# A change to a kernel

A Trainium2 kernel in Tile for eight cores. Each change is traced through the code before it is run; then its result is given, and at the end why.

## The inputs

From the reference program:

~~~python
kernel_name = 'mk_macaron_d1_jaxref_r8_2fffa6'
~~~

The reference program's inputs, by name, type and shape, before any split over the cores:

~~~text
L0_attn_hidden_states: bfloat16 [8, 256, 512]
L0_attn_Wq: bfloat16 [4096, 512]
L0_attn_Wk: bfloat16 [1024, 512]
L0_attn_Wv: bfloat16 [1024, 512]
L0_attn_Wo: bfloat16 [512, 4096]
L0_ffn_router_w: bfloat16 [512, 16]
L0_ffn_router_b: bfloat16 [16]
L0_ffn_router_bias: bfloat16 [16]
L0_ffn_ew1: bfloat16 [16, 512, 128]
L0_ffn_eb1: bfloat16 [16, 128]
L0_ffn_ew2: bfloat16 [16, 512, 128]
L0_ffn_eb2: bfloat16 [16, 128]
L0_ffn_ew3: bfloat16 [16, 128, 512]
L0_ffn_eb3: bfloat16 [16, 512]
L0_ffn_sw1: bfloat16 [512, 256]
L0_ffn_sb1: bfloat16 [256]
L0_ffn_sw2: bfloat16 [512, 256]
L0_ffn_sb2: bfloat16 [256]
L0_ffn_sw3: bfloat16 [256, 512]
L0_ffn_sb3: bfloat16 [512]
~~~

## The kernel

This version passes the check below.

~~~python
import numpy as np
import ml_dtypes
import concourse.tile as tile
import concourse.bass as bass
from concourse import mybir
BF = mybir.dt.bfloat16
F32 = mybir.dt.float32
U32 = mybir.dt.uint32
ACTF = mybir.ActivationFunctionType
ALU = mybir.AluOpType
AX = mybir.AxisListType
S, E, H, KV, D = 256, 512, 32, 8, 128
NE, INTER, SI = 16, 128, 256
SCALE = 1.0 / float(np.sqrt(D))
NEG = -1e30
def input_shard_spec():
    return {"L0_attn_hidden_states": (("core_a", "core_b", "hbm"), None, None)}
def kernel(tc, ins, outs):
    nc = tc.nc
    out = outs[0]
    x_in = ins["L0_attn_hidden_states"]
    I = lambda k: ins["L0_ffn_" + k][tuple(slice(None) for _ in ins["L0_ffn_" + k].shape)]
    Wq, Wk, Wv, Wo = (ins["L0_attn_W" + c] for c in "qkvo")
    inv = 1.0 / (10000.0 ** (np.arange(0, D, 2, dtype=np.float32) / D))
    ang = np.arange(S, dtype=np.float32)[None, :] * inv[:, None]
    ang = np.concatenate([ang, ang], 0)
    sgn = np.concatenate([np.ones((64, 1)), -np.ones((64, 1))], 0)
    tabs = np.stack([np.cos(ang), np.sin(ang) * sgn], 1).astype(ml_dtypes.bfloat16)
    tabs_d = nc.inline_tensor(tabs, name="rope_tabs")
    ii = np.arange(128)
    mA = np.where(ii[None, :] >= ii[:, None], 0.0, NEG)
    mB = np.where(ii[None, :] <= ii[:, None], 0.0, NEG)
    cst = np.concatenate([np.eye(128), np.tile(mA, 4), np.tile(mB, 4)], 1).astype(ml_dtypes.bfloat16)
    cst_d = nc.inline_tensor(cst, name="cst_tab")
    iota_d = nc.inline_tensor(np.tile(np.arange(16, dtype=np.float32)[None], (128, 1)), name="iota_tab")
    with (
        tc.sbuf_pool(name="w", bufs=1) as W,
        tc.sbuf_pool(name="a", bufs=1) as A,
        tc.sbuf_pool(name="t", bufs=2) as T,
        tc.psum_pool(name="ps", bufs=6) as PS,
        tc.psum_pool(name="acc", bufs=2) as PA,
    ):
        x = A.tile([128, 2, E], BF, name="x")
        nc.sync.dma_start(x[:], x_in[0].rearrange("(t p) e -> p t e", p=128))
        cs = W.tile([128, 128 + 1024], BF, name="cs")
        nc.scalar.dma_start(cs[:], cst_d[:])
        ident = cs[:, 0:128]
        mask = [cs[:, 128:640], cs[:, 640:1152]]
        iota = W.tile([128, 16], F32, name="iota")
        nc.scalar.dma_start(iota[:], iota_d[:])
        rw = W.tile([128, 4, NE], BF, name="rw")
        nc.scalar.dma_start(rw[:], I("router_w").rearrange("(p c) e -> p c e", c=4))
        rbb = W.tile([128, 2, NE], BF, name="rbb")
        nc.scalar.dma_start(rbb[:, 0, :], I("router_b")[None, :].broadcast_to([128, NE]))
        nc.scalar.dma_start(rbb[:, 1, :], I("router_bias")[None, :].broadcast_to([128, NE]))
        brow = W.tile([36, 128], BF, name="brow")
        nc.scalar.dma_start(brow[0:16, :], I("eb1"))
        nc.scalar.dma_start(brow[16:32, :], I("eb2"))
        nc.scalar.dma_start(brow[32:34, :], I("sb1").rearrange("(a b) -> a b", b=128))
        nc.scalar.dma_start(brow[34:36, :], I("sb2").rearrange("(a b) -> a b", b=128))
        b3 = W.tile([17, E], BF, name="b3")
        nc.scalar.dma_start(b3[0:16, :], I("eb3"))
        nc.scalar.dma_start(b3[16:17, :], I("sb3")[None, :])
        sw1 = W.tile([128, 4, SI], BF, name="sw1")
        sw2 = W.tile([128, 4, SI], BF, name="sw2")
        sw3 = W.tile([128, 2, E], BF, name="sw3")
        nc.sync.dma_start(sw1[:], I("sw1").rearrange("(p c) i -> p c i", c=4))
        nc.sync.dma_start(sw2[:], I("sw2").rearrange("(p c) i -> p c i", c=4))
        nc.sync.dma_start(sw3[:], I("sw3").rearrange("(k p) e -> p k e", p=128))
        ew1, ew2, ew3 = [], [], []
        for e in range(NE):
            for lst, nm, src in ((ew1, "ew1", I("ew1")), (ew2, "ew2", I("ew2"))):
                t = W.tile([128, 4, INTER], BF, name=f"{nm}_{e}")
                nc.sync.dma_start(t[:], src[e].rearrange("(p c) i -> p c i", c=4))
                lst.append(t)
            t = W.tile([128, E], BF, name=f"ew3_{e}")
            nc.sync.dma_start(t[:], I("ew3")[e])
            ew3.append(t)
        tabs_t = W.tile([128, 2, S], BF, name="tabs")
        nc.scalar.dma_start(tabs_t[:], tabs_d[:])
        WkT = W.tile([128, 4, KV * D], BF, name="WkT")
        WvT = W.tile([128, 4, KV * D], BF, name="WvT")
        WqT = [W.tile([128, 4, 4 * D], BF, name=f"WqT{g}", tag=f"WqT{g}") for g in range(KV)]
        WoT = [W.tile([128, 4, E], BF, name=f"WoT{g}", tag=f"WoT{g}" if g < 4 else f"WqT{g - 4}") for g in range(KV)]
        nc.sync.dma_start_transpose(WkT[:], Wk[:, :])
        nc.sync.dma_start_transpose(WvT[:], Wv[:, :])
        for g in range(KV):
            nc.sync.dma_start_transpose(WqT[g][:], Wq[g * 512:(g + 1) * 512, :])
        for g in range(KV):
            nc.sync.dma_start_transpose(WoT[g][:], Wo[:, g * 512:(g + 1) * 512])
        mhalf = W.tile([128, 1], F32, name="mhalf")
        nc.vector.memset(mhalf[:], -0.5)
        def psum(shape, dt, name):
            return PS.tile(shape, dt, name=name, tag="ps")
        bT_ps = psum([128, 36], BF, "bT_ps")
        nc.tensor.transpose(bT_ps[:], brow[:], ident[0:36, 0:36])
        bT = W.tile([128, 36], F32, name="bT")
        nc.vector.tensor_copy(bT[:], bT_ps[:])
        def layernorm_T(src, t, strided, dst):
            st = T.tile([128, 6], F32, name="st")
            nc.vector.bn_stats(st[:], src)
            mv = T.tile([128, 2], F32, name="mv")
            nc.vector.bn_aggr(mv[:], st[:])
            rstd = T.tile([128, 1], F32, name="rstd")
            ve = T.tile([128, 1], F32, name="ve")
            nc.vector.tensor_scalar(ve[:], mv[:, 1:2], 1e-5, None, ALU.add)
            nc.gpsimd.tensor_tensor(rstd[:], ve[:], mhalf[:], ALU.pow)
            xn = T.tile([128, E], BF, name="xn")
            nc.vector.tensor_scalar(xn[:], src, mv[:, 0:1], rstd[:], ALU.subtract, ALU.mult)
            tp = psum([128, 4, 128], BF, "tp")
            for c in range(4):
                if strided:
                    src_c = xn[:].rearrange("p (q c) -> p c q", c=4)[:, c, :]
                else:
                    src_c = xn[:, c * 128:(c + 1) * 128]
                nc.tensor.transpose(tp[:, c, :], src_c, ident)
            nc.vector.tensor_copy(dst[:, :, t * 128:(t + 1) * 128], tp[:])
        def ffn(xs, tag, finish):
            xT = A.tile([128, 4, S], BF, name="xT_" + tag)
            gT = A.tile([17, S], BF, name="gT_" + tag)
            G = A.tile([128, NE, S], BF, name="G_" + tag, tag="G")
            acc = []
            for t in range(2):
                layernorm_T(xs[t], t, True, xT)
                lg = psum([128, NE], F32, "lg")
                for c in range(4):
                    nc.tensor.matmul(lg[:], lhsT=xT[:, c, t * 128:(t + 1) * 128], rhs=rw[:, c, :],
                                     start=(c == 0), stop=(c == 3))
                l = T.tile([128, NE], F32, name="l")
                nc.vector.tensor_tensor(l[:], lg[:], rbb[:, 0, :], ALU.add)
                nm = T.tile([128, 1], F32, name="nm")
                nc.vector.tensor_reduce(nm[:], l[:], axis=AX.X, op=ALU.max, negate=True)
                ex = T.tile([128, NE], F32, name="ex")
                sm = T.tile([128, 1], F32, name="sm")
                nc.scalar.activation(ex[:], l[:], ACTF.Exp, bias=nm[:], accum_out=sm[:])
                rs = T.tile([128, 1], F32, name="rs")
                nc.vector.reciprocal(rs[:], sm[:])
                sc = T.tile([128, NE], F32, name="sc")
                nc.vector.scalar_tensor_tensor(sc[:], ex[:], rs[:], rbb[:, 1, :], ALU.mult, ALU.add)
                m8 = T.tile([128, 8], F32, name="m8")
                i8 = T.tile([128, 8], U32, name="i8")
                nc.vector.max_with_indices(m8[:], i8[:], sc[:])
                i8f = T.tile([128, 8], F32, name="i8f")
                nc.vector.tensor_copy(i8f[:], i8[:])
                ga = T.tile([128, NE], F32, name="ga")
                nc.vector.tensor_scalar(ga[:], iota[:], i8f[:, 0:1], m8[:, 0:1], ALU.is_equal, ALU.mult)
                gb = T.tile([128, NE], F32, name="gb")
                nc.vector.tensor_scalar(gb[:], iota[:], i8f[:, 1:2], m8[:, 1:2], ALU.is_equal, ALU.mult)
                gate = T.tile([128, 17], BF, name="gate")
                nc.vector.memset(gate[:, 16:17], 1.0)
                nc.vector.tensor_tensor(gate[:, 0:16], ga[:], gb[:], ALU.add)
                gps = psum([17, 128], BF, "gps")
                nc.tensor.transpose(gps[:], gate[:], ident)
                nc.vector.tensor_copy(gT[:, t * 128:(t + 1) * 128], gps[:])
                a = PA.tile([128, E], F32, name="acc", tag="acc")
                acc.append(a)
                nc.tensor.matmul(a[:], lhsT=gT[:, t * 128:(t + 1) * 128], rhs=b3[:], start=True, stop=False)
            for e2 in range(0, NE, 2):
                gp = psum([128, 2, S], F32, "gp")
                for j in range(2):
                    e = e2 + j
                    nc.tensor.matmul(gp[:, j, :], lhsT=ident[0:17, e:e + 1].broadcast_to([17, 128]), rhs=gT[:],
                                     start=True, stop=True)
                nc.scalar.copy(G[:, e2:e2 + 2, :], gp[:])
            def branch(w1, w2, b1c, b2c, w3, g, last):
                h1 = psum([128, S], F32, "h1")
                h2 = psum([128, S], F32, "h2")
                for c in range(4):
                    nc.tensor.matmul(h1[:], lhsT=w1[:, c, :], rhs=xT[:, c, :], start=(c == 0), stop=(c == 3))
                for c in range(4):
                    nc.tensor.matmul(h2[:], lhsT=w2[:, c, :], rhs=xT[:, c, :], start=(c == 0), stop=(c == 3))
                s1 = T.tile([128, S], BF, name="s1")
                nc.scalar.activation(s1[:], h1[:], ACTF.Silu, bias=bT[:, b1c:b1c + 1])
                if g is not None:
                    s2 = T.tile([128, S], BF, name="s2")
                    nc.gpsimd.tensor_tensor(s2[:], s1[:], g, ALU.mult)
                    s1 = s2
                hh = T.tile([128, S], BF, name="hh")
                nc.vector.scalar_tensor_tensor(hh[:], h2[:], bT[:, b2c:b2c + 1], s1[:], ALU.add, ALU.mult)
                for t in range(2):
                    nc.tensor.matmul(acc[t][:], lhsT=hh[:, t * 128:(t + 1) * 128], rhs=w3, start=False, stop=last)
            for k in range(2):
                branch(sw1[:, :, k * 128:(k + 1) * 128], sw2[:, :, k * 128:(k + 1) * 128], 32 + k, 34 + k,
                       sw3[:, k, :], None, False)
            for e in range(NE):
                branch(ew1[e][:], ew2[e][:], e, 16 + e, ew3[e][:], G[:, e, :], e == NE - 1)
            for t in range(2):
                finish(t, acc[t])
        x2 = [A.tile([128, E], F32, name=f"x2_{t}") for t in range(2)]
        def fin1(t, a):
            nc.vector.scalar_tensor_tensor(x2[t][:], a[:], 0.5, x[:, t, :], ALU.mult, ALU.add)
        ffn([x[:, 0, :], x[:, 1, :]], "f1", fin1)
        xaT = A.tile([128, 4, S], BF, name="xaT")
        for t in range(2):
            layernorm_T(x2[t][:], t, False, xaT)
        cosb = tabs_t[:, 0:1, :].broadcast_to([128, 2, S])
        sinb = tabs_t[:, 1:2, :].broadcast_to([128, 2, S])
        def proj_rope(w, dst):
            pq = psum([128, 2, S], F32, "pq")
            for j in range(2):
                for c in range(4):
                    nc.tensor.matmul(pq[:, j, :], lhsT=w[:, c, j * 128:(j + 1) * 128], rhs=xaT[:, c, :],
                                     start=(c == 0), stop=(c == 3))
            raw = T.tile([128, 2, S], BF, name="raw", bufs=3)
            nc.scalar.copy(raw[:], pq[:])
            qc = T.tile([128, 2, S], BF, name="qc", bufs=3)
            nc.vector.tensor_tensor(qc[:], raw[:], cosb, ALU.mult)
            qs = T.tile([128, 2, S], BF, name="qs", bufs=3)
            nc.vector.tensor_tensor(qs[0:64], raw[64:128], sinb[64:128], ALU.mult)
            nc.vector.tensor_tensor(qs[64:128], raw[0:64], sinb[0:64], ALU.mult)
            nc.gpsimd.tensor_tensor(dst, qc[:], qs[:], ALU.add)
        kT = A.tile([128, KV, S], BF, name="kT")
        for g2 in range(0, KV, 2):
            proj_rope(WkT[:, :, g2 * 128:(g2 + 2) * 128], kT[:, g2:g2 + 2, :])
        v = A.tile([128, 2, KV * D], BF, name="v")
        for t in range(2):
            for n in range(2):
                pv = psum([128, 512], F32, "pv")
                for c in range(4):
                    nc.tensor.matmul(pv[:], lhsT=xaT[:, c, t * 128:(t + 1) * 128], rhs=WvT[:, c, n * 512:(n + 1) * 512],
                                     start=(c == 0), stop=(c == 3))
                nc.vector.tensor_copy(v[:, t, n * 512:(n + 1) * 512], pv[:])
        oacc = [PA.tile([128, E], F32, name="oacc", tag="acc") for _ in range(2)]
        for g in range(KV):
            qT = T.tile([128, 4, S], BF, name="qT", bufs=3)
            for h2 in range(0, 4, 2):
                proj_rope(WqT[g][:, :, h2 * 128:(h2 + 2) * 128], qT[:, h2:h2 + 2, :])
            for b in range(2):
                qs_, ks_ = b * 128, (1 - b) * 128
                sp = psum([128, 4, 128], F32, "sp")
                for h in range(4):
                    nc.tensor.matmul(sp[:, h, :], lhsT=qT[:, h, qs_:qs_ + 128], rhs=kT[:, g, ks_:ks_ + 128],
                                     start=True, stop=False, skip_group_check=True)
                nc.tensor.matmul(sp[:].rearrange("p h q -> p (h q)"), lhsT=ident, rhs=mask[b], start=False, stop=True, skip_group_check=True)
                mx = T.tile([128, 4], F32, name="mx", bufs=4)
                nc.vector.tensor_reduce(mx[:], sp[:], axis=AX.X, op=ALU.max)
                nmx = T.tile([128, 4], F32, name="nmx", bufs=4)
                nc.vector.tensor_scalar(nmx[:], mx[:], -SCALE, None, ALU.mult)
                p = T.tile([128, 4, 128], BF, name="p", bufs=4)
                sums = T.tile([128, 4], F32, name="sums", bufs=4)
                for h in range(4):
                    nc.scalar.activation(p[:, h, :], sp[:, h, :], ACTF.Exp, bias=nmx[:, h:h + 1], scale=SCALE,
                                         accum_out=sums[:, h:h + 1])
                rec = T.tile([128, 4], F32, name="rec", bufs=4)
                nc.vector.reciprocal(rec[:], sums[:])
                pn = T.tile([128, 4, 128], BF, name="pn", bufs=4)
                for h in range(4):
                    nc.gpsimd.tensor_scalar(pn[:, h, :], p[:, h, :], rec[:, h:h + 1], None, ALU.mult)
                pT_ps = psum([128, 4, 128], BF, "pT_ps")
                for h in range(4):
                    nc.tensor.transpose(pT_ps[:, h, :], pn[:, h, :], ident)
                pT = T.tile([128, 512], BF, name="pT", bufs=3)
                nc.scalar.copy(pT[:], pT_ps[:].rearrange("p h q -> p (h q)"))
                av = psum([128, 4, 128], F32, "av")
                nc.tensor.matmul(av[:].rearrange("p h q -> p (h q)"), lhsT=v[:, 1 - b, g * 128:(g + 1) * 128], rhs=pT[:], start=True, stop=True)
                aT = T.tile([128, 4, 128], BF, name="aT", bufs=3)
                nc.vector.tensor_copy(aT[:], av[:])
                for h in range(4):
                    nc.tensor.matmul(oacc[b][:], lhsT=aT[:, h, :], rhs=WoT[g][:, h, :],
                                     start=(g == 0 and h == 0), stop=(g == KV - 1 and h == 3))
        x3 = [A.tile([128, E], F32, name=f"x3_{t}") for t in range(2)]
        for t in range(2):
            nc.vector.tensor_tensor(x3[t][:], oacc[t][:], x2[t][:], ALU.add)
        mine = A.tile([128, 2, E], BF, name="mine")
        every = A.tile([128, 8, 2 * E], BF, name="every", tag="G")
        def fin2(t, a):
            nc.vector.scalar_tensor_tensor(mine[:, t, :], a[:], 0.5, x3[t][:], ALU.mult, ALU.add)
        ffn([x3[0][:], x3[1][:]], "f2", fin2)
        with tc.collective(replica_groups=[list(range(8))], shared_outs=[every[:]], sems=1) as cc:
            (recv,) = cc.sems
            cc.remote_dma_broadcast_einops(every[:], mine[:].rearrange("p t e -> p (t e)"), remote_sem=recv,
                                           repeat="R p f -> S p R f")
            cc.wait_inc(recv, 16, acquire=[every[:]])
        for r in range(8):
            nc.sync.dma_start(out[r].rearrange("(t p) e -> p t e", p=128),
                              every[:, r, :].rearrange("p (t e) -> p t e", t=2))
~~~

## The check

Each version is built for the chip and then run in the instruction-level simulator with its race detector on. The run must end, and the outputs must be finite and agree with the reference within bounds. A version can fail by a data race, a semaphore race, a deadlock, NaN or inf, wrong values, a read of memory that it has not written, or a refusal by the build. The simulator fills memory that was never written with NaN and refuses most reads of bytes that still belong to an earlier tile. Tile gives a tile its slot at its first write; tiles of one tag take their slots in the order in which the code first writes them, while other ready work may be reordered; a deadlock over slots is found when the kernel is built.

## Change 1, to the kernel above

~~~diff
--- before.py
+++ after.py
@@ -6,20 +6,27 @@
 BF = mybir.dt.bfloat16
 F32 = mybir.dt.float32
 U32 = mybir.dt.uint32
+I32 = mybir.dt.int32
 ACTF = mybir.ActivationFunctionType
 ALU = mybir.AluOpType
 AX = mybir.AxisListType
+ET = mybir.EngineType
 S, E, H, KV, D = 256, 512, 32, 8, 128
 NE, INTER, SI = 16, 128, 256
+NS = 4
 SCALE = 1.0 / float(np.sqrt(D))
 NEG = -1e30
+WHY = "an index that max_index found in a row of 16"
+WHYN = "a count of 16 flags"
 def input_shard_spec():
     return {"L0_attn_hidden_states": (("core_a", "core_b", "hbm"), None, None)}
 def kernel(tc, ins, outs):
     nc = tc.nc
     out = outs[0]
     x_in = ins["L0_attn_hidden_states"]
-    I = lambda k: ins["L0_ffn_" + k][tuple(slice(None) for _ in ins["L0_ffn_" + k].shape)]
+    def I(k):
+        h = ins["L0_ffn_" + k]
+        return h[tuple(slice(None) for _ in h.shape)]
     Wq, Wk, Wv, Wo = (ins["L0_attn_W" + c] for c in "qkvo")
     inv = 1.0 / (10000.0 ** (np.arange(0, D, 2, dtype=np.float32) / D))
     ang = np.arange(S, dtype=np.float32)[None, :] * inv[:, None]
@@ -30,169 +37,254 @@
     ii = np.arange(128)
     mA = np.where(ii[None, :] >= ii[:, None], 0.0, NEG)
     mB = np.where(ii[None, :] <= ii[:, None], 0.0, NEG)
-    cst = np.concatenate([np.eye(128), np.tile(mA, 4), np.tile(mB, 4)], 1).astype(ml_dtypes.bfloat16)
+    cst = np.concatenate([np.eye(128), np.ones((128, 16)), np.tile(mA, 4), np.tile(mB, 4)], 1).astype(ml_dtypes.bfloat16)
     cst_d = nc.inline_tensor(cst, name="cst_tab")
-    iota_d = nc.inline_tensor(np.tile(np.arange(16, dtype=np.float32)[None], (128, 1)), name="iota_tab")
+    io = np.concatenate([np.tile(np.arange(16, dtype=np.float32)[None], (128, 1)),
+                         np.arange(128, dtype=np.float32)[:, None], np.full((128, 1), -0.5, np.float32)], 1)
+    io_d = nc.inline_tensor(np.ascontiguousarray(io), name="io_tab")
     with (
         tc.sbuf_pool(name="w", bufs=1) as W,
         tc.sbuf_pool(name="a", bufs=1) as A,
         tc.sbuf_pool(name="t", bufs=2) as T,
-        tc.psum_pool(name="ps", bufs=6) as PS,
+        tc.psum_pool(name="ps", bufs=4) as PS,
+        tc.psum_pool(name="tp", bufs=2) as PT,
         tc.psum_pool(name="acc", bufs=2) as PA,
     ):
-        x = A.tile([128, 2, E], BF, name="x")
-        nc.sync.dma_start(x[:], x_in[0].rearrange("(t p) e -> p t e", p=128))
-        cs = W.tile([128, 128 + 1024], BF, name="cs")
-        nc.scalar.dma_start(cs[:], cst_d[:])
-        ident = cs[:, 0:128]
-        mask = [cs[:, 128:640], cs[:, 640:1152]]
-        iota = W.tile([128, 16], F32, name="iota")
-        nc.scalar.dma_start(iota[:], iota_d[:])
+        x = [A.tile([128, E], BF, name=f"x{t}") for t in range(2)]
+        for t in range(2):
+            nc.sync.dma_start(x[t][:], x_in[0, t * 128:(t + 1) * 128, :])
+        iot = W.tile([128, 18], F32, name="iot")
+        nc.scalar.dma_start(iot[:], io_d[:])
+        iota, iotap, mhalf = iot[:, 0:16], iot[0:16, 16:17], iot[:, 17:18]
+        cs = W.tile([128, 144 + 1024], BF, name="cs")
+        nc.scalar.dma_start(cs[:, 0:144], cst_d[:, 0:144])
+        ident, ones = cs[:, 0:128], cs[:, 128:144]
+        mask = [cs[:, 144:656], cs[:, 656:1168]]
         rw = W.tile([128, 4, NE], BF, name="rw")
         nc.scalar.dma_start(rw[:], I("router_w").rearrange("(p c) e -> p c e", c=4))
         rbb = W.tile([128, 2, NE], BF, name="rbb")
         nc.scalar.dma_start(rbb[:, 0, :], I("router_b")[None, :].broadcast_to([128, NE]))
         nc.scalar.dma_start(rbb[:, 1, :], I("router_bias")[None, :].broadcast_to([128, NE]))
-        brow = W.tile([36, 128], BF, name="brow")
-        nc.scalar.dma_start(brow[0:16, :], I("eb1"))
-        nc.scalar.dma_start(brow[16:32, :], I("eb2"))
-        nc.scalar.dma_start(brow[32:34, :], I("sb1").rearrange("(a b) -> a b", b=128))
-        nc.scalar.dma_start(brow[34:36, :], I("sb2").rearrange("(a b) -> a b", b=128))
+        eb = W.tile([16, 2, 128], BF, name="eb")
+        nc.gpsimd.dma_start(eb[:, 0, :], I("eb1"))
+        nc.gpsimd.dma_start(eb[:, 1, :], I("eb2"))
+        sb = W.tile([2, 2, 128], BF, name="sb")
+        nc.gpsimd.dma_start(sb[:, 0, :], I("sb1").rearrange("(a b) -> a b", b=128))
+        nc.gpsimd.dma_start(sb[:, 1, :], I("sb2").rearrange("(a b) -> a b", b=128))
         b3 = W.tile([17, E], BF, name="b3")
-        nc.scalar.dma_start(b3[0:16, :], I("eb3"))
-        nc.scalar.dma_start(b3[16:17, :], I("sb3")[None, :])
+        nc.gpsimd.dma_start(b3[0:16, :], I("eb3"))
+        nc.gpsimd.dma_start(b3[16:17, :], I("sb3")[None, :])
         sw1 = W.tile([128, 4, SI], BF, name="sw1")
         sw2 = W.tile([128, 4, SI], BF, name="sw2")
         sw3 = W.tile([128, 2, E], BF, name="sw3")
         nc.sync.dma_start(sw1[:], I("sw1").rearrange("(p c) i -> p c i", c=4))
         nc.sync.dma_start(sw2[:], I("sw2").rearrange("(p c) i -> p c i", c=4))
         nc.sync.dma_start(sw3[:], I("sw3").rearrange("(k p) e -> p k e", p=128))
-        ew1, ew2, ew3 = [], [], []
-        for e in range(NE):
-            for lst, nm, src in ((ew1, "ew1", I("ew1")), (ew2, "ew2", I("ew2"))):
-                t = W.tile([128, 4, INTER], BF, name=f"{nm}_{e}")
-                nc.sync.dma_start(t[:], src[e].rearrange("(p c) i -> p c i", c=4))
-                lst.append(t)
-            t = W.tile([128, E], BF, name=f"ew3_{e}")
-            nc.sync.dma_start(t[:], I("ew3")[e])
-            ew3.append(t)
+        nc.scalar.dma_start(cs[:, 144:], cst_d[:, 144:])
         tabs_t = W.tile([128, 2, S], BF, name="tabs")
         nc.scalar.dma_start(tabs_t[:], tabs_d[:])
+        WvT = W.tile([128, 4, KV * D], BF, name="WvT")
         WkT = W.tile([128, 4, KV * D], BF, name="WkT")
-        WvT = W.tile([128, 4, KV * D], BF, name="WvT")
         WqT = [W.tile([128, 4, 4 * D], BF, name=f"WqT{g}", tag=f"WqT{g}") for g in range(KV)]
-        WoT = [W.tile([128, 4, E], BF, name=f"WoT{g}", tag=f"WoT{g}" if g < 4 else f"WqT{g - 4}") for g in range(KV)]
+        WoT = [W.tile([128, 4, E], BF, name=f"WoT{g}") for g in range(KV)]
+        nc.sync.dma_start_transpose(WvT[:], Wv[:, :])
         nc.sync.dma_start_transpose(WkT[:], Wk[:, :])
-        nc.sync.dma_start_transpose(WvT[:], Wv[:, :])
-        for g in range(KV):
-            nc.sync.dma_start_transpose(WqT[g][:], Wq[g * 512:(g + 1) * 512, :])
-        for g in range(KV):
-            nc.sync.dma_start_transpose(WoT[g][:], Wo[:, g * 512:(g + 1) * 512])
-        mhalf = W.tile([128, 1], F32, name="mhalf")
-        nc.vector.memset(mhalf[:], -0.5)
+        for g in range(KV + 3):
+            if g < KV:
+                nc.sync.dma_start_transpose(WqT[g][:], Wq[g * 512:(g + 1) * 512, :])
+            if g >= 3:
+                nc.sync.dma_start_transpose(WoT[g - 3][:], Wo[:, (g - 3) * 512:(g - 2) * 512])
         def psum(shape, dt, name):
             return PS.tile(shape, dt, name=name, tag="ps")
-        bT_ps = psum([128, 36], BF, "bT_ps")
-        nc.tensor.transpose(bT_ps[:], brow[:], ident[0:36, 0:36])
-        bT = W.tile([128, 36], F32, name="bT")
-        nc.vector.tensor_copy(bT[:], bT_ps[:])
-        def layernorm_T(src, t, strided, dst):
+        sb_ps = psum([128, 4], F32, "sb_ps")
+        for j in range(2):
+            nc.tensor.matmul(sb_ps[:, 2 * j:2 * j + 2], lhsT=sb[:, j, :], rhs=ident[0:2, 0:2], start=True, stop=True)
+        sbT = W.tile([128, 4], F32, name="sbT")
+        nc.vector.tensor_copy(sbT[:], sb_ps[:])
+        def layernorm_T(src, strided, dst):
             st = T.tile([128, 6], F32, name="st")
             nc.vector.bn_stats(st[:], src)
             mv = T.tile([128, 2], F32, name="mv")
             nc.vector.bn_aggr(mv[:], st[:])
-            rstd = T.tile([128, 1], F32, name="rstd")
             ve = T.tile([128, 1], F32, name="ve")
             nc.vector.tensor_scalar(ve[:], mv[:, 1:2], 1e-5, None, ALU.add)
-            nc.gpsimd.tensor_tensor(rstd[:], ve[:], mhalf[:], ALU.pow)
+            rstd = T.tile([128, 1], F32, name="rstd")
+            nc.gpsimd.tensor_tensor(rstd[:], ve[:], mhalf, ALU.pow)
             xn = T.tile([128, E], BF, name="xn")
             nc.vector.tensor_scalar(xn[:], src, mv[:, 0:1], rstd[:], ALU.subtract, ALU.mult)
-            tp = psum([128, 4, 128], BF, "tp")
+            tp = PT.tile([128, 4, 128], BF, name="tpx", tag="tp")
             for c in range(4):
-                if strided:
-                    src_c = xn[:].rearrange("p (q c) -> p c q", c=4)[:, c, :]
-                else:
-                    src_c = xn[:, c * 128:(c + 1) * 128]
+                src_c = xn[:].rearrange("p (q c) -> p c q", c=4)[:, c, :] if strided else xn[:, c * 128:(c + 1) * 128]
                 nc.tensor.transpose(tp[:, c, :], src_c, ident)
-            nc.vector.tensor_copy(dst[:, :, t * 128:(t + 1) * 128], tp[:])
-        def ffn(xs, tag, finish):
-            xT = A.tile([128, 4, S], BF, name="xT_" + tag)
-            gT = A.tile([17, S], BF, name="gT_" + tag)
-            G = A.tile([128, NE, S], BF, name="G_" + tag, tag="G")
-            acc = []
-            for t in range(2):
-                layernorm_T(xs[t], t, True, xT)
-                lg = psum([128, NE], F32, "lg")
+            nc.vector.tensor_copy(dst, tp[:])
+        class FFN:
+            def __init__(self, srcs, tag, slot_tags):
+                self.nt, self.tag = len(srcs), tag
+                self.n = n = 128 * self.nt
+                self.slot_tags = slot_tags
+                self.xT = A.tile([128, 4, n], BF, name="xT_" + tag)
+                self.gT = A.tile([17, n], BF, name="gT_" + tag)
+                self.acc = [None] * self.nt
+                cn = None
+                gates = []
+                for t, src in enumerate(srcs):
+                    layernorm_T(src, True, self.xT[:, :, t * 128:(t + 1) * 128])
+                    lg = psum([128, NE], F32, "lg")
+                    for c in range(4):
+                        nc.tensor.matmul(lg[:], lhsT=self.xT[:, c, t * 128:(t + 1) * 128], rhs=rw[:, c, :],
+                                         start=(c == 0), stop=(c == 3))
+                    l = T.tile([128, NE], F32, name="l")
+                    nc.vector.tensor_tensor(l[:], lg[:], rbb[:, 0, :], ALU.add)
+                    nm = T.tile([128, 1], F32, name="nm")
+                    nc.vector.tensor_reduce(nm[:], l[:], axis=AX.X, op=ALU.max, negate=True)
+                    ex = T.tile([128, NE], F32, name="ex")
+                    sm = T.tile([128, 1], F32, name="sm")
+                    nc.scalar.activation(ex[:], l[:], ACTF.Exp, bias=nm[:], accum_out=sm[:])
+                    rs = T.tile([128, 1], F32, name="rs")
+                    nc.vector.reciprocal(rs[:], sm[:])
+                    sc = T.tile([128, NE], F32, name="sc")
+                    nc.vector.scalar_tensor_tensor(sc[:], ex[:], rs[:], rbb[:, 1, :], ALU.mult, ALU.add)
+                    m8 = T.tile([128, 8], F32, name="m8")
+                    i8 = T.tile([128, 8], U32, name="i8")
+                    nc.vector.max_with_indices(m8[:], i8[:], sc[:])
+                    i8f = T.tile([128, 2], F32, name="i8f")
+                    nc.vector.tensor_copy(i8f[:], i8[:, 0:2])
+                    ga = T.tile([128, NE], F32, name="ga")
+                    nc.vector.tensor_scalar(ga[:], iota, i8f[:, 0:1], m8[:, 0:1], ALU.is_equal, ALU.mult)
+                    gb = T.tile([128, NE], F32, name="gb")
+                    nc.vector.tensor_scalar(gb[:], iota, i8f[:, 1:2], m8[:, 1:2], ALU.is_equal, ALU.mult)
+                    gate = T.tile([128, 17], BF, name="gate")
+                    nc.gpsimd.memset(gate[:, 16:17], 1.0)
+                    nc.vector.tensor_tensor(gate[:, 0:16], ga[:], gb[:], ALU.add)
+                    nz = T.tile([128, NE], BF, name="nz")
+                    nc.vector.tensor_scalar(nz[:], gate[:, 0:16], 0.0, None, ALU.not_equal)
+                    gates.append((gate, nz))
+                cn = psum([16, NE], F32, "cn")
+                for t in range(self.nt):
+                    nc.tensor.matmul(cn[:], lhsT=ones, rhs=gates[t][1][:], start=(t == 0), stop=(t == self.nt - 1))
+                key = T.tile([16, NE], F32, name="key")
+                nc.vector.scalar_tensor_tensor(key[:], cn[:], 32.0, iota[0:16, :], ALU.mult, ALU.add)
+                idx = A.tile([16, 16], U32, name="idx_" + tag)
+                k8 = T.tile([16, 8], F32, name="k8")
+                nc.vector.max_with_indices(k8[:], idx[:, 0:8], key[:])
+                self.idx = idx
+                self.regs = {}
+                idf = T.tile([16, 16], F32, name="idf")
+                nc.vector.tensor_copy(idf[:, 0:8], idx[:, 0:8])
+                self.P = A.tile([16, 16], BF, name="P_" + tag)
+                nc.vector.tensor_scalar(self.P[:, 0:8], idf[:, 0:8], iotap, None, ALU.is_equal)
+                key2 = T.tile([16, NE], F32, name="key2")
+                nc.vector.match_replace(key2[:], k8[:], key[:], -1.0)
+                k8b = T.tile([16, 8], F32, name="k8b")
+                nc.vector.max_with_indices(k8b[:], idx[:, 8:16], key2[:])
+                nc.vector.tensor_copy(idf[:, 8:16], idx[:, 8:16])
+                nc.vector.tensor_scalar(self.P[:, 8:16], idf[:, 8:16], iotap, None, ALU.is_equal)
+                self.nf = T.tile([16, NE], F32, name="nf")
+                nact = T.tile([16, 1], F32, name="nact")
+                nc.vector.tensor_scalar(self.nf[:], key[:], 31.5, 0.0, ALU.is_gt, ALU.add, accum_out=nact[:])
+                self.ni = A.tile([16, 1], I32, name="ni_" + tag)
+                nc.vector.tensor_copy(self.ni[:], nact[:])
+                for t in range(self.nt):
+                    gps = PT.tile([17, 128], BF, name="gps", tag="tp")
+                    nc.tensor.transpose(gps[:], gates[t][0][:], ident)
+                    nc.vector.tensor_copy(self.gT[:, t * 128:(t + 1) * 128], gps[:])
+                self.G = A.tile([128, NE, n], BF, name="G_" + tag, tag="G")
+                bps = psum([128, 2, 16], F32, "bps")
+                for j in range(2):
+                    nc.tensor.matmul(bps[:, j, :], lhsT=eb[:, j, :], rhs=self.P[:], start=True, stop=True)
+                self.bT = A.tile([128, 2, 16], F32, name="bT_" + tag)
+                nc.vector.tensor_copy(self.bT[:], bps[:])
+                self.w = {}
+            def load_regs(self, s0, n):
+                _, vals = nc.values_load_multi_w_load_instructions(
+                    self.idx[0:1, s0:s0 + n], engines=[ET.Activation, ET.Pool], min_val=0, max_val=NE - 1,
+                    skip_runtime_bounds_check_because=WHY)
+                for j, v in enumerate(vals):
+                    self.regs[s0 + j] = v
+            def load(self, s):
+                e = self.regs[s]
+                pool, tg = self.slot_tags[s]
+                w = pool.tile([128, 3, E], BF, name=f"slot{s}_{self.tag}", tag=tg)
+                for j, (nm, eng) in enumerate((("ew1", nc.scalar), ("ew2", nc.gpsimd))):
+                    eng.dma_start(w[:, j, :].rearrange("p (c i) -> p c i", c=4),
+                                  I(nm)[bass.ds(e, 1)].rearrange("o (p c) i -> p (o c) i", c=4))
+                nc.gpsimd.dma_start(w[:, 2, :], I("ew3")[bass.ds(e, 1)].rearrange("o p e -> p (o e)"))
+                self.w[s] = w
+            def gates(self, s0, ns):
+                n = self.n
+                per = 512 // n
+                for s in range(s0, s0 + ns, per):
+                    gp = psum([128, per, n], F32, "gp")
+                    for j in range(per):
+                        nc.tensor.matmul(gp[:, j, :], lhsT=self.P[:, s + j:s + j + 1].broadcast_to([16, 128]),
+                                         rhs=self.gT[0:16, :], start=True, stop=True)
+                    nc.scalar.copy(self.G[:, s:s + per, :], gp[:])
+            def branch(self, w1, w2, b1, b2, w3, g, first=False):
+                n = self.n
+                hp = psum([128, 2, n], F32, "hp")
+                for j, w in enumerate((w1, w2)):
+                    for c in range(4):
+                        nc.tensor.matmul(hp[:, j, :], lhsT=w(c), rhs=self.xT[:, c, :], start=(c == 0), stop=(c == 3))
+                s1 = T.tile([128, n], BF, name="s1")
+                nc.scalar.activation(s1[:], hp[:, 0, :], ACTF.Silu, bias=b1)
+                hh = T.tile([128, n], BF, name="hh")
+                nc.vector.scalar_tensor_tensor(hh[:], hp[:, 1, :], b2, s1[:], ALU.add, ALU.mult)
+                if g is not None:
+                    hg = T.tile([128, n], BF, name="hg")
+                    nc.vector.tensor_tensor(hg[:], hh[:], g, ALU.mult)
+                    hh = hg
+                for t in range(self.nt):
+                    nc.tensor.matmul(self.acc[t][:], lhsT=hh[:, t * 128:(t + 1) * 128], rhs=w3, start=first, stop=False)
+            def shared(self):
+                for t in range(self.nt):
+                    self.acc[t] = PA.tile([128, E], F32, name="facc", tag="acc")
+                for k in range(2):
+                    self.branch(lambda c: sw1[:, c, k * 128:(k + 1) * 128], lambda c: sw2[:, c, k * 128:(k + 1) * 128],
+                                sbT[:, k:k + 1], sbT[:, 2 + k:3 + k], sw3[:, k, :], None, first=(k == 0))
+            def slot(self, s):
+                w = self.w[s]
+                self.branch(lambda c: w[:, 0, c * 128:(c + 1) * 128], lambda c: w[:, 1, c * 128:(c + 1) * 128],
+                            self.bT[:, 0, s:s + 1], self.bT[:, 1, s:s + 1], w[:, 2, :], self.G[:, s, :])
+            def rest(self):
+                n_act = nc.values_load(self.ni[0:1, 0:1], min_val=0, max_val=NE, skip_runtime_bounds_check_because=WHYN)
+                def level(s0, ends):
+                    with tc.If(n_act > s0):
+                        s1 = ends[0]
+                        self.load_regs(s0, s1 - s0)
+                        for s in range(s0, s1):
+                            self.load(s)
+                        self.gates(s0, s1 - s0)
+                        for s in range(s0, s1):
+                            self.slot(s)
+                        if len(ends) > 1:
+                            level(s1, ends[1:])
+                level(NS, [6, 8, 16])
+            def finish(self, res, dst):
+                for t in range(self.nt):
+                    nc.tensor.matmul(self.acc[t][:], lhsT=self.gT[:, t * 128:(t + 1) * 128], rhs=b3[:], start=False, stop=True)
+                    nc.vector.scalar_tensor_tensor(dst[t], self.acc[t][:], 0.5, res[t], ALU.mult, ALU.add)
+        x2 = [A.tile([128, E], F32, name=f"x2_{t}") for t in range(2)]
+        f1 = FFN([x[0][:], x[1][:]], "f1", [(W, f"sl{s}") for s in range(8)] + [(W, f"sl{s}") for s in range(8)])
+        f1.load_regs(0, NS)
+        for s in range(NS):
+            f1.load(s)
+        f1.shared()
+        f1.gates(0, NS)
+        for s in range(NS):
+            f1.slot(s)
+        f1.rest()
+        f1.finish([x[0][:], x[1][:]], [x2[0][:], x2[1][:]])
+        xaT = A.tile([128, 4, S], BF, name="xaT")
+        v = A.tile([128, 2, KV * D], BF, name="v")
+        for t in range(2):
+            layernorm_T(x2[t][:], False, xaT[:, :, t * 128:(t + 1) * 128])
+        for t in range(2):
+            for n in range(2):
+                pv = psum([128, 512], F32, "pv")
                 for c in range(4):
-                    nc.tensor.matmul(lg[:], lhsT=xT[:, c, t * 128:(t + 1) * 128], rhs=rw[:, c, :],
+                    nc.tensor.matmul(pv[:], lhsT=xaT[:, c, t * 128:(t + 1) * 128], rhs=WvT[:, c, n * 512:(n + 1) * 512],
                                      start=(c == 0), stop=(c == 3))
-                l = T.tile([128, NE], F32, name="l")
-                nc.vector.tensor_tensor(l[:], lg[:], rbb[:, 0, :], ALU.add)
-                nm = T.tile([128, 1], F32, name="nm")
-                nc.vector.tensor_reduce(nm[:], l[:], axis=AX.X, op=ALU.max, negate=True)
-                ex = T.tile([128, NE], F32, name="ex")
-                sm = T.tile([128, 1], F32, name="sm")
-                nc.scalar.activation(ex[:], l[:], ACTF.Exp, bias=nm[:], accum_out=sm[:])
-                rs = T.tile([128, 1], F32, name="rs")
-                nc.vector.reciprocal(rs[:], sm[:])
-                sc = T.tile([128, NE], F32, name="sc")
-                nc.vector.scalar_tensor_tensor(sc[:], ex[:], rs[:], rbb[:, 1, :], ALU.mult, ALU.add)
-                m8 = T.tile([128, 8], F32, name="m8")
-                i8 = T.tile([128, 8], U32, name="i8")
-                nc.vector.max_with_indices(m8[:], i8[:], sc[:])
-                i8f = T.tile([128, 8], F32, name="i8f")
-                nc.vector.tensor_copy(i8f[:], i8[:])
-                ga = T.tile([128, NE], F32, name="ga")
-                nc.vector.tensor_scalar(ga[:], iota[:], i8f[:, 0:1], m8[:, 0:1], ALU.is_equal, ALU.mult)
-                gb = T.tile([128, NE], F32, name="gb")
-                nc.vector.tensor_scalar(gb[:], iota[:], i8f[:, 1:2], m8[:, 1:2], ALU.is_equal, ALU.mult)
-                gate = T.tile([128, 17], BF, name="gate")
-                nc.vector.memset(gate[:, 16:17], 1.0)
-                nc.vector.tensor_tensor(gate[:, 0:16], ga[:], gb[:], ALU.add)
-                gps = psum([17, 128], BF, "gps")
-                nc.tensor.transpose(gps[:], gate[:], ident)
-                nc.vector.tensor_copy(gT[:, t * 128:(t + 1) * 128], gps[:])
-                a = PA.tile([128, E], F32, name="acc", tag="acc")
-                acc.append(a)
-                nc.tensor.matmul(a[:], lhsT=gT[:, t * 128:(t + 1) * 128], rhs=b3[:], start=True, stop=False)
-            for e2 in range(0, NE, 2):
-                gp = psum([128, 2, S], F32, "gp")
-                for j in range(2):
-                    e = e2 + j
-                    nc.tensor.matmul(gp[:, j, :], lhsT=ident[0:17, e:e + 1].broadcast_to([17, 128]), rhs=gT[:],
-                                     start=True, stop=True)
-                nc.scalar.copy(G[:, e2:e2 + 2, :], gp[:])
-            def branch(w1, w2, b1c, b2c, w3, g, last):
-                h1 = psum([128, S], F32, "h1")
-                h2 = psum([128, S], F32, "h2")
-                for c in range(4):
-                    nc.tensor.matmul(h1[:], lhsT=w1[:, c, :], rhs=xT[:, c, :], start=(c == 0), stop=(c == 3))
-                for c in range(4):
-                    nc.tensor.matmul(h2[:], lhsT=w2[:, c, :], rhs=xT[:, c, :], start=(c == 0), stop=(c == 3))
-                s1 = T.tile([128, S], BF, name="s1")
-                nc.scalar.activation(s1[:], h1[:], ACTF.Silu, bias=bT[:, b1c:b1c + 1])
-                if g is not None:
-                    s2 = T.tile([128, S], BF, name="s2")
-                    nc.gpsimd.tensor_tensor(s2[:], s1[:], g, ALU.mult)
-                    s1 = s2
-                hh = T.tile([128, S], BF, name="hh")
-                nc.vector.scalar_tensor_tensor(hh[:], h2[:], bT[:, b2c:b2c + 1], s1[:], ALU.add, ALU.mult)
-                for t in range(2):
-                    nc.tensor.matmul(acc[t][:], lhsT=hh[:, t * 128:(t + 1) * 128], rhs=w3, start=False, stop=last)
-            for k in range(2):
-                branch(sw1[:, :, k * 128:(k + 1) * 128], sw2[:, :, k * 128:(k + 1) * 128], 32 + k, 34 + k,
-                       sw3[:, k, :], None, False)
-            for e in range(NE):
-                branch(ew1[e][:], ew2[e][:], e, 16 + e, ew3[e][:], G[:, e, :], e == NE - 1)
-            for t in range(2):
-                finish(t, acc[t])
-        x2 = [A.tile([128, E], F32, name=f"x2_{t}") for t in range(2)]
-        def fin1(t, a):
-            nc.vector.scalar_tensor_tensor(x2[t][:], a[:], 0.5, x[:, t, :], ALU.mult, ALU.add)
-        ffn([x[:, 0, :], x[:, 1, :]], "f1", fin1)
-        xaT = A.tile([128, 4, S], BF, name="xaT")
-        for t in range(2):
-            layernorm_T(x2[t][:], t, False, xaT)
+                nc.scalar.copy(v[:, t, n * 512:(n + 1) * 512], pv[:])
         cosb = tabs_t[:, 0:1, :].broadcast_to([128, 2, S])
         sinb = tabs_t[:, 1:2, :].broadcast_to([128, 2, S])
         def proj_rope(w, dst):
@@ -204,7 +296,7 @@
             raw = T.tile([128, 2, S], BF, name="raw", bufs=3)
             nc.scalar.copy(raw[:], pq[:])
             qc = T.tile([128, 2, S], BF, name="qc", bufs=3)
-            nc.vector.tensor_tensor(qc[:], raw[:], cosb, ALU.mult)
+            nc.gpsimd.tensor_tensor(qc[:], raw[:], cosb, ALU.mult)
             qs = T.tile([128, 2, S], BF, name="qs", bufs=3)
             nc.vector.tensor_tensor(qs[0:64], raw[64:128], sinb[64:128], ALU.mult)
             nc.vector.tensor_tensor(qs[64:128], raw[0:64], sinb[0:64], ALU.mult)
@@ -212,65 +304,98 @@
         kT = A.tile([128, KV, S], BF, name="kT")
         for g2 in range(0, KV, 2):
             proj_rope(WkT[:, :, g2 * 128:(g2 + 2) * 128], kT[:, g2:g2 + 2, :])
-        v = A.tile([128, 2, KV * D], BF, name="v")
+        qT = A.tile([128, H, S], BF, name="qT")
+        oacc = [PA.tile([128, E], F32, name="oacc", tag="acc") for _ in range(2)]
+        x3 = [A.tile([128, E], F32, name=f"x3_{t}") for t in range(2)]
+        def q_proj(g):
+            for h2 in range(0, 4, 2):
+                proj_rope(WqT[g][:, :, h2 * 128:(h2 + 2) * 128], qT[:, g * 4 + h2:g * 4 + h2 + 2, :])
+        def scores(g, b):
+            qs_, ks_ = b * 128, (1 - b) * 128
+            sp = psum([128, 4, 128], F32, "sp")
+            nc.tensor.matmul(sp[:].rearrange("p h q -> p (h q)"), lhsT=ident, rhs=mask[b], start=True, stop=True)
+            for h in range(4):
+                nc.tensor.matmul(sp[:, h, :], lhsT=qT[:, g * 4 + h, qs_:qs_ + 128], rhs=kT[:, g, ks_:ks_ + 128],
+                                 start=False, stop=True, skip_group_check=True)
+            mx = T.tile([128, 4], F32, name="mx", bufs=4)
+            nc.vector.tensor_reduce(mx[:], sp[:], axis=AX.X, op=ALU.max)
+            nmx = T.tile([128, 4], F32, name="nmx", bufs=4)
+            nc.vector.tensor_scalar(nmx[:], mx[:], -SCALE, None, ALU.mult)
+            p = T.tile([128, 4, 128], BF, name="p", bufs=4)
+            sums = T.tile([128, 4], F32, name="sums", bufs=4)
+            for h in range(4):
+                nc.scalar.activation(p[:, h, :], sp[:, h, :], ACTF.Exp, bias=nmx[:, h:h + 1], scale=SCALE,
+                                     accum_out=sums[:, h:h + 1])
+            rec = T.tile([128, 4], F32, name="rec", bufs=4)
+            nc.vector.reciprocal(rec[:], sums[:])
+            pn = T.tile([128, 4, 128], BF, name="pn", bufs=4)
+            for h in range(4):
+                nc.vector.tensor_scalar(pn[:, h, :], p[:, h, :], rec[:, h:h + 1], None, ALU.mult)
+            return pn
+        def transp(pn):
+            pT_ps = PT.tile([128, 4, 128], BF, name="pT_ps", tag="tp")
+            for h in range(4):
+                nc.tensor.transpose(pT_ps[:, h, :], pn[:, h, :], ident)
+            pT = T.tile([128, 512], BF, name="pT", bufs=3)
+            nc.scalar.copy(pT[:], pT_ps[:].rearrange("p h q -> p (h q)"))
+            return pT
+        def av(g, b, pT):
+            ps = PT.tile([128, 4, 128], F32, name="av", tag="tp")
+            nc.tensor.matmul(ps[:].rearrange("p h q -> p (h q)"), lhsT=v[:, 1 - b, g * 128:(g + 1) * 128], rhs=pT[:],
+                             start=True, stop=True)
+            aT = T.tile([128, 4, 128], BF, name="aT", bufs=3)
+            nc.vector.tensor_copy(aT[:], ps[:])
+            return aT
+        def wo(g, b, aT):
+            for h in range(4):
+                nc.tensor.matmul(oacc[b][:], lhsT=aT[:, h, :], rhs=WoT[g][:, h, :],
+                                 start=(g == 0 and h == 0), stop=(g == KV - 1 and h == 3))
+        seq = [(g, 0) for g in range(KV)] + [(g, 1) for g in range(KV)]
+        pns, pts, ats = {}, {}, {}
+        q_proj(0)
+        for i in range(len(seq) + 3):
+            if 2 <= i < len(seq) + 2:
+                pass
+            if 1 <= i <= len(seq):
+                pts[i - 1] = transp(pns.pop(i - 1))
+            if i < len(seq):
+                if i + 1 < KV:
+                    q_proj(i + 1)
+                pns[i] = scores(*seq[i])
+            if 1 <= i <= len(seq):
+                ats[i - 1] = av(*seq[i - 1], pts.pop(i - 1))
+            if 2 <= i <= len(seq) + 1:
+                wo(*seq[i - 2], ats.pop(i - 2))
+            if i - 2 == KV - 1:
+                nc.vector.tensor_tensor(x3[0][:], oacc[0][:], x2[0][:], ALU.add)
+            if i - 2 == 2 * KV - 1:
+                nc.vector.tensor_tensor(x3[1][:], oacc[1][:], x2[1][:], ALU.add)
+        mine = [A.tile([128, E], BF, name=f"mine{t}") for t in range(2)]
+        every = [A.tile([128, 8, E], BF, name=f"every{t}") for t in range(2)]
+        extra = [(W, f"sl{s}") for s in range(NS, 8)]
+        f2a = FFN([x3[0][:]], "f2a", [(W, f"sl{s}") for s in range(NS)] + extra * 3)
+        f2a.load_regs(0, NS)
+        for s in range(NS):
+            f2a.load(s)
+        f2a.shared()
+        f2a.gates(0, NS)
+        for s in range(NS):
+            f2a.slot(s)
+        f2b = FFN([x3[1][:]], "f2b", [(W, f"WqT{s}") for s in range(NS)] + extra * 3)
+        f2b.load_regs(0, NS)
+        for s in range(NS):
+            f2b.load(s)
+        f2b.shared()
+        f2a.rest()
+        f2a.finish([x3[0][:]], [mine[0][:]])
+        f2b.gates(0, NS)
+        for s in range(NS):
+            f2b.slot(s)
+        f2b.rest()
+        f2b.finish([x3[1][:]], [mine[1][:]])
         for t in range(2):
-            for n in range(2):
-                pv = psum([128, 512], F32, "pv")
-                for c in range(4):
-                    nc.tensor.matmul(pv[:], lhsT=xaT[:, c, t * 128:(t + 1) * 128], rhs=WvT[:, c, n * 512:(n + 1) * 512],
-                                     start=(c == 0), stop=(c == 3))
-                nc.vector.tensor_copy(v[:, t, n * 512:(n + 1) * 512], pv[:])
-        oacc = [PA.tile([128, E], F32, name="oacc", tag="acc") for _ in range(2)]
-        for g in range(KV):
-            qT = T.tile([128, 4, S], BF, name="qT", bufs=3)
-            for h2 in range(0, 4, 2):
-                proj_rope(WqT[g][:, :, h2 * 128:(h2 + 2) * 128], qT[:, h2:h2 + 2, :])
-            for b in range(2):
-                qs_, ks_ = b * 128, (1 - b) * 128
-                sp = psum([128, 4, 128], F32, "sp")
-                for h in range(4):
-                    nc.tensor.matmul(sp[:, h, :], lhsT=qT[:, h, qs_:qs_ + 128], rhs=kT[:, g, ks_:ks_ + 128],
-                                     start=True, stop=False, skip_group_check=True)
-                nc.tensor.matmul(sp[:].rearrange("p h q -> p (h q)"), lhsT=ident, rhs=mask[b], start=False, stop=True, skip_group_check=True)
-                mx = T.tile([128, 4], F32, name="mx", bufs=4)
-                nc.vector.tensor_reduce(mx[:], sp[:], axis=AX.X, op=ALU.max)
-                nmx = T.tile([128, 4], F32, name="nmx", bufs=4)
-                nc.vector.tensor_scalar(nmx[:], mx[:], -SCALE, None, ALU.mult)
-                p = T.tile([128, 4, 128], BF, name="p", bufs=4)
-                sums = T.tile([128, 4], F32, name="sums", bufs=4)
-                for h in range(4):
-                    nc.scalar.activation(p[:, h, :], sp[:, h, :], ACTF.Exp, bias=nmx[:, h:h + 1], scale=SCALE,
-                                         accum_out=sums[:, h:h + 1])
-                rec = T.tile([128, 4], F32, name="rec", bufs=4)
-                nc.vector.reciprocal(rec[:], sums[:])
-                pn = T.tile([128, 4, 128], BF, name="pn", bufs=4)
-                for h in range(4):
-                    nc.gpsimd.tensor_scalar(pn[:, h, :], p[:, h, :], rec[:, h:h + 1], None, ALU.mult)
-                pT_ps = psum([128, 4, 128], BF, "pT_ps")
-                for h in range(4):
-                    nc.tensor.transpose(pT_ps[:, h, :], pn[:, h, :], ident)
-                pT = T.tile([128, 512], BF, name="pT", bufs=3)
-                nc.scalar.copy(pT[:], pT_ps[:].rearrange("p h q -> p (h q)"))
-                av = psum([128, 4, 128], F32, "av")
-                nc.tensor.matmul(av[:].rearrange("p h q -> p (h q)"), lhsT=v[:, 1 - b, g * 128:(g + 1) * 128], rhs=pT[:], start=True, stop=True)
-                aT = T.tile([128, 4, 128], BF, name="aT", bufs=3)
-                nc.vector.tensor_copy(aT[:], av[:])
-                for h in range(4):
-                    nc.tensor.matmul(oacc[b][:], lhsT=aT[:, h, :], rhs=WoT[g][:, h, :],
-                                     start=(g == 0 and h == 0), stop=(g == KV - 1 and h == 3))
-        x3 = [A.tile([128, E], F32, name=f"x3_{t}") for t in range(2)]
-        for t in range(2):
-            nc.vector.tensor_tensor(x3[t][:], oacc[t][:], x2[t][:], ALU.add)
-        mine = A.tile([128, 2, E], BF, name="mine")
-        every = A.tile([128, 8, 2 * E], BF, name="every", tag="G")
-        def fin2(t, a):
-            nc.vector.scalar_tensor_tensor(mine[:, t, :], a[:], 0.5, x3[t][:], ALU.mult, ALU.add)
-        ffn([x3[0][:], x3[1][:]], "f2", fin2)
-        with tc.collective(replica_groups=[list(range(8))], shared_outs=[every[:]], sems=1) as cc:
-            (recv,) = cc.sems
-            cc.remote_dma_broadcast_einops(every[:], mine[:].rearrange("p t e -> p (t e)"), remote_sem=recv,
-                                           repeat="R p f -> S p R f")
-            cc.wait_inc(recv, 16, acquire=[every[:]])
-        for r in range(8):
-            nc.sync.dma_start(out[r].rearrange("(t p) e -> p t e", p=128),
-                              every[:, r, :].rearrange("p (t e) -> p t e", t=2))
+            with tc.collective(replica_groups=[list(range(8))], shared_outs=[every[t][:]], sems=1) as cc:
+                (recv,) = cc.sems
+                cc.remote_dma_broadcast_einops(every[t][:], mine[t][:], remote_sem=recv, repeat="R p f -> S p R f")
+                cc.wait_inc(recv, 16, acquire=[every[t][:]])
+            nc.sync.dma_start(out[:, t * 128:(t + 1) * 128, :].rearrange("r p e -> p r e"), every[t][:])
~~~

### Trace

1. The hunks in order.
   - Header: `I32`, `ET`, `NS`, and `I` rewritten as a function.
   - Constants: `cst` gains 16 columns of ones; `io` merges iota, partition index and -0.5.
   - Pools: PSUM becomes `ps` 4, `tp` 2, `acc` 2.
   - Loads: `x` is split in two, `eb`/`sb` replace `brow`, and all `ew*` tiles go.
   - Weights: every `WoT` gets its own tag, and the transposes are interleaved.
   - FFN: a class with 16 expert slots in tags `sl0..7` (or `WqT0..3`), registers for dynamic DMA, and nested `tc.If`.
   - Attention: `qT` becomes one full tile, and the heads are software-pipelined.
   - Second FFN: two halves, `f2a` and `f2b`.
   - Output: two `every` tiles outside tag `G`, and two collectives.

2. PSUM count. 4 + 2 + 2 is 8 banks of 2 KiB. Among the largest tiles are `hp` [128,2,256] F32, `sp`, `av` and `facc`, each 2,048 bytes. It fits exactly.

3. Routing. `key = 32*cn + iota`. `cn` is at most 256, so the key is at most 8,207, exact in fp32 and distinct per expert. The first eight go to `idx[:, 0:8]`. `match_replace` sets them to -1 and the next eight go to `idx[:, 8:16]`. `P[e,s]` is 1 where `idf` equals `iotap`. An active expert has key at least 32, and `31.5` separates it from an idle one at most 15. Every row of `cn` is the same because `lhsT=ones`, so reading row 0 suffices. Values are sound.

4. Could `gates` leave part of `G` unwritten? For f1, n = 256 and `per` is 2: ranges 0..3, 4..5, 6..7, 8..15. For f2, `per` is 4: `gates(4,2)` writes 4..7, `gates(6,2)` writes 6..9, `gates(8,8)` writes 8..15. The overlap rewrites equal values, and the last column is 15. Each slot's gate is written before `slot(s)`.

5. Do the accumulators keep their sum? Slot 0 of `shared` uses `first=(k == 0)`, the rest `start=False`, and `finish` closes with `stop=True`. Each `facc` fills a bank, so no foreign group clears its bits. In `hp`, the group j=1 starts after j=0 has ended; the Trainium skill's PSUM page says `first_mm` clears bits, not data, so half 0 keeps its result. In `scores` the mask matmul starts the whole bank and the heads add to it. All close on these flags.

6. Slot waits in f2a's last level. `extra * 3` maps 8..11 and 12..15 both to `sl4..sl7`, and all eight `load` calls stand before the `slot` calls. `load(12)` needs `sl4` back from `slot(8)`. `slot(8)` needs `w[8]`, the gates and free PSUM, none of which depends on `load(12)`. While `load(12)` has no slot, that ready work may be ordered ahead. No cycle is visible. f1 has eight tags, so 8..15 reuse 0..7, whose branches precede them.

7. Shared tag `G`. `f2b.G` is created early, but its first write is `f2b.gates(0, NS)`, after `f2a.rest()` has made the last read of `f2a.G`. `f2b` slots in `WqT0..3` first write after the last `q_proj`; 3,072 bytes fit in 4,096. Tag `acc`: `f2a` takes the bank of `oacc[0]`, which is read into `x3[0]`, and `f2b` takes that of `oacc[1]`. Ordered.

8. SBUF space, since the sharing that had kept `WoT4..7` inside the `WqT` slots is gone. W, bytes per partition:
   - `iot` 72, `cs` 2,336, `rw` 128, `rbb` 64, `eb` 512, `sb` 512, `b3` 1,024: 4,648.
   - `sw1..3` 6,144, `tabs` 1,024, `WvT`+`WkT` 16,384: running 28,200.
   - `WqT` 8 × 4,096 = 32,768, `WoT` 32,768, `sbT` 16, `sl0..7` 8 × 3,072 = 24,576: W = 118,328.

9. A, one slot per name:
   - `x` 2,048, f1's `xT`, `gT`, `idx`, `P`, `ni`, `bT` 2,788, `G` 16 × 256 × 2 = 8,192: 13,028.
   - `x2` 4,096, `xaT` 2,048, `v` 4,096, `kT` 4,096, `qT` 32 × 256 × 2 = 16,384: 43,748.
   - `x3` 4,096, `mine` 2,048, `every` 2 × 8,192 = 16,384: 66,276.
   - f2a and f2b, 1,508 each: A = 69,292.

10. T:
   - Double-buffered tags: small tiles and `xn` 1,858, plus `s1`, `hh`, `hg` 1,536; 3,394 × 2 = 6,788.
   - Three buffers: `raw`, `qc`, `qs`, `pT`, `aT`, 5,120 × 3 = 15,360.
   - Four buffers: `p`, `pn` and four 16-byte tiles, 2,112 × 4 = 8,448.
   - T = 30,596.

11. Sum: 118,328 + 69,292 + 30,596 = 218,216. The Trainium skill's SBUF page gives 224 KiB active and about 208 KiB usable after the descriptor scratch, which is 212,992. The excess is 5,224 bytes before padding of small tiles, which only adds.

12. Is the method of counting sound? Applied to the passing kernel: W about 125,844 (the `ew` tiles 49,152, `WoT` only 16,384), A 44,032 (`every` shares `G`), T about 36,500; near 206,400, under the limit. The change frees about 24 KiB of expert weights, but adds 16 KiB of `WoT`, a net 10 KiB for `qT`, and 8 KiB for `every` beside `G`. The names must be separate tags, as `x2_0` and `x2_1` live together with `bufs=1`. All three pools stay open to the end, so no region is handed back.

13. Remaining places. The `rearrange` of a size-one `o` into `(o c)` merges a unit dimension. Loads on Activation and Pool match `engines=[ET.Activation, ET.Pool]`. GpSimd takes `qc` from SBUF operands only. Each `every[t]` is read after `wait_inc(recv, 16, ...)`. The number of registers held across nested blocks cannot be settled from the printed lines.

14. Weighing: the dataflow, bank and slot checks close. The space sum does not; it is met while the kernel is built, before any run. The remaining doubt is the exact usable size, which is stated only as approximate. The forecast is a refusal for lack of SBUF space.

Verdict before the run: the build refuses it (chance of passing: 27 in 100).

### Result

The version was refused by the build.

~~~text
ValueError: Not enough space for pool "t" with 30.625 kb per partition, max_allocated=0 in MemoryType.SB. There was 24.5 kb per partition left
Pool allocated at kernel.py:59
~~~

## Trying a fix

Steps 8 to 11 found this. The message asks 30.625 kb for pool "t", which step 10 counts as 30,596 bytes before padding, and offers 24.5 kb: 6.125 kb short. Step 12 names the 8 KiB that moving `every` out of tag `G` added; one half can return.

~~~diff
--- before.py
+++ after.py
@@ -372,5 +372,5 @@
                 nc.vector.tensor_tensor(x3[1][:], oacc[1][:], x2[1][:], ALU.add)
         mine = [A.tile([128, E], BF, name=f"mine{t}") for t in range(2)]
-        every = [A.tile([128, 8, E], BF, name=f"every{t}") for t in range(2)]
+        every = [A.tile([128, 8, E], BF, name=f"every{t}", tag="G" if t == 1 else "every0") for t in range(2)]
         extra = [(W, f"sl{s}") for s in range(NS, 8)]
         f2a = FFN([x3[0][:]], "f2a", [(W, f"sl{s}") for s in range(NS)] + extra * 3)
~~~

Tag `G` is already 8,192 bytes and `every1` has that size, so pool `a` shrinks by 8 KiB: 24.5 becomes 32.5 kb against 30.625. `every1` is first written by the last collective, after `f2b.rest()` read `f2b.G`, so no slot cycle arises, and the passing kernel shared this tag in the same way. Doubt remains over what the space error hid: the reuse of `sl4` to `sl7` in the last nested level, and registers. Chance of passing: 66 in 100.

The patched version passed the check.

The run confirms that one 8,192-byte tile back in tag `G` is enough, and that the slot reuse and registers it left in doubt pass; the patched version was not run on a chip. It cures the fault. It gives up an overlap: peers' pushes into `every1` now wait until this core has last read `f2b.G`. The `every0` tile keeps its own slot, so its collective is free of that wait.

## Why change 1 failed

The deciding rule is capacity: the pools open together must fit in one partition, about 208 KiB usable by the Trainium skill's SBUF page, and each tag takes its largest tile, rounded up to 32 bytes, times its buffers. Before the change, `WoT4..7` lay in `WqT` slots and `every` in tag `G`, which kept the total under that.

On a chip. The build refuses this version, so no program exists and nothing reaches a chip.

The trace in hindsight. The forecast was right. Steps 8 to 12 decided it; the sums 118,328, 69,292 and 30,596 recount exactly. The unpadded excess of 5,224 bytes is 1,048 below the message's shortfall; 32-byte padding explains 888 bytes of that, 764 of them in pool `t`, and 160 stay unassigned. One false number, in step 12: "T about 36,500; near 206,400"; the passing kernel's `t` sums to 36,076 and the total to 205,952, still under the limit. The doubt over the exact usable size no longer matters: the message prints the space left for `t`, though not the total. The doubt over registers across nested `tc.If` blocks, and the slot reuse of step 6, are settled by the patched version, which keeps those lines and passes.

To carry over. When a rewrite removes tag sharing between tiles (here `WoT`/`WqT` and `every`/`G`), or adds or enlarges tiles (here `qT`), add up per partition all SBUF pools that are open together. Count each tag once, as its largest tile padded to 32 bytes times its buffers, and compare the sum with about 208 KiB.
